# A change to a kernel

A Trainium2 kernel in raw Bass. Each change is traced through the code before it is run; then its result is given, and at the end why.

## The inputs

From the reference program:

~~~python
kernel_name = 'mk_gnn_resnorm_d4_gnn_r32_dc1c43'
~~~

The reference program's inputs, by name, type and shape:

~~~text
x: float32 [3125, 32]
src: int32 [53125]
dst: int32 [53125]
edge_attr_2: float32 [53125, 2]
L0_gnn_W_gat: float32 [32, 128]
L0_gnn_attn_l: float32 [4, 32]
L0_gnn_attn_r: float32 [4, 32]
L0_gnn_W_ih: float32 [96, 128]
L0_gnn_W_hh: float32 [96, 32]
L0_gnn_b_ih: float32 [96]
L0_gnn_b_hh: float32 [96]
L1_gnn_lambda_max: float32 [1]
L1_gnn_cheb_W: float32 [96, 32]
L1_gnn_cheb_b: float32 [32]
L1_gnn_src_W: float32 [32, 32]
L1_gnn_src_b: float32 [32]
L1_gnn_dst_W: float32 [32, 32]
L1_gnn_dst_b: float32 [32]
L1_gnn_attn: float32 [1, 32]
L2_gnn_weight: float32 [4, 4, 32, 32]
L3_gnn_beta: float32 [1]
~~~

## The kernel

This version passes the check below. Parts that the changes do not touch are left out, as marked.

~~~python
from contextlib import ExitStack
import concourse.bass as bass
from concourse import mybir
F32 = mybir.dt.float32
I32 = mybir.dt.int32
BF16 = mybir.dt.bfloat16
F16 = mybir.dt.float16
U16 = mybir.dt.uint16
ALU = mybir.AluOpType
ACT = mybir.ActivationFunctionType
X_AXIS = mybir.AxisListType.X
BIG = 1.0e30
# ... lines 13 to 16 left out
class Count:
    def __init__(self, n=0):
        self.n = n
        self.reg = None
        self.per = 0
    def up(self, k=1):
        self.n += k
        return self.at()
    def at(self, ahead=0):
        if self.reg is None:
            return self.n + ahead
        return self.reg * self.per + (self.n + ahead)
    def enter(self, reg, per):
        self.reg, self.per, self.first = reg, per, self.n
    def leave(self, turns):
        assert self.n - self.first == self.per, (self.n - self.first, self.per)
        self.n = self.first + self.per * turns
        self.reg = None
def gnn_kernel(nc, x, src, dst, edge_attr, W_gat, attn_l, attn_r, W_ih, W_hh, b_ih, b_hh,
# ... lines 36 to 38 left out
    H = attn_l.shape[0]
    P = 128
    NP = 125
    J = N // NP
    T = E // NP
    L = 25
    CH = T // L
    TURNS = (CH - 5) // 2
    HG = D + 1
    C0 = H * HG + H
    C1 = HG + 1
    W0 = D + 2 * H
    KV, KU = weight.shape[1], weight.shape[0]
    K2 = KU * KV
    CELLS = KU - 1
    CORNERS = 4
    YROW = CELLS * CELLS * CORNERS * D
    assert K2 * D == 512 and KU == KV == 4 and L == J and H * D == P
    assert N == NP * J and E == NP * T and T == CH * L and CH == 2 * TURNS + 5
# ... lines 58 to 62 left out
    SPLINE_ORDER = [("transpose", 0), ("product", 0), ("transpose", 1)] + \
        [step for g in range(2, last + 1) for step in (("transpose", g), ("product", g - 1))] + [("product", last)]
    MID = N // 2
    assert MID <= 2048
    BANK = 512
    LS = 5
    SLOTS = L // LS
# ... lines 70 to 75 stand in the diff
    PAD = 4
    ROUND = float(1 << 23)
    SLOT = 16
    with ExitStack() as ctx:
        def sb(name, shape, dt=F32):
            return ctx.enter_context(nc.sbuf_tensor(name, shape, dt))
        def sem(name):
            return ctx.enter_context(nc.semaphore(name))
# ... lines 84 to 93 left out
        starts4_dram = dram("starts4_dram", (P * T, H))
# ... lines 95 to 99 left out
        same = sb("same", [NP, T])
# ... lines 101 to 119 left out
        rows = sb("rows", [P, 2, L * W0])
        scan = sb("scan", [P, 2, L * C0])
        edges_d = sb("edges_d", [P, T * D])
# ... lines 123 to 146 left out
        first_row = sb("first_row", [P, W0])
# ... lines 148 to 153 left out
        lot_i = sb("lot_i", [P, LOTS], I32)
        lot_f = sb("lot_f", [NP, LOTS])
# ... lines 156 to 163 left out
        w_lr = sb("w_lr", [D, 2 * H])
# ... lines 165 to 176 left out
        ps = ctx.enter_context(nc.psum_tensor("ps", [P, 8, 512], F32))
# ... lines 178 to 186 left out
        vec_done = sem("vec_done")
# ... lines 188 to 195 left out
        cells_made = sem("cells_made")
        products_stored = [sem("products_stored0"), sem("products_stored1")]
        table_stored = sem("table_stored")
# ... lines 199 to 205 stand in the diff
        src_loaded = sem("src_loaded")
        rows_in = [sem("rows_in0"), sem("rows_in1")]
        srcT_made = sem("srcT_made")
# ... lines 209 to 213 left out
        last_hot_ready = sem("last_hot_ready")
        last_hot_begun = sem("last_hot_begun")
        rows_gathered = sem("rows_gathered")
# ... lines 217 to 235 left out
        def chunks(eng, counts, step, between=None):
            before = [c.n for c, per in counts]
            step(0, 0, 0)
            step(1, 1, L)
            if between:
                between()
            counts = [(c, c.n - n if per is None else per) for (c, per), n in zip(counts, before)]
            with eng.Fori(0, TURNS) as turn:
                for c, per in counts:
                    c.enter(turn, per)
                step(2, 0, turn * (2 * L) + 2 * L)
                step(3, 1, turn * (2 * L) + 3 * L)
            for c, per in counts:
                c.leave(TURNS)
            for k in range(CH - 3, CH):
                step(k, k % 2, k * L)
        PASSES = {
            "gat": (tab0_dram, W0, scan0_dram, C0, H),
            "cheb0": (tab_cheb_dram[0], D, scanD_dram, D, 0),
            "cheb1": (tab_cheb_dram[1], D, scanD_dram, D, 0),
            "gatv2": (tab_fsrc_dram, D, scan1_dram, C1, 1),
# ... lines 257 to 263 stand in the diff
            return nodes16[:, :].bitcast(BF16)[:, 0:3 * J * w].rearrange("p (i c) -> p i c", i=3)
        def flat2(t):
            return t[0:NP, :, :].rearrange("p a b -> p (a b)")
        def source_hots(name):
            if name == "gat":
                lots = [flat2(agg), flat2(aggn), flat2(work), flat2(work2)]
            elif name in ("cheb0", "cheb1"):
                lots = [edges_d[0:NP, :]]
            else:
                lots = [flat2(agg), flat2(aggn), smallT[0:NP, :], scan[0:NP, 0, L * C1:], scan[0:NP, 1, L * C1:]]
            n = PE_COLS[name] * NP + PAD
            cut = [a.bitcast(BF16)[:, i * n:(i + 1) * n] for a in lots for i in range(2 * a.shape[1] // n)]
# ... lines 276 to 281 stand in the diff
            return range(cut, n) if half else range(0, cut)
        def scan_views(name):
            C = max(PASSES[name][4], 0) * HG or D
            free = edges_d[0:NP, T * H:] if name == "gat" else bigT[0:NP, :]
            z = [free[:, b * C * L:(b + 1) * C * L].rearrange("p (c t) -> p c t", t=L) for b in range(2)]
            return z, free[:, 2 * C * L:3 * C * L].rearrange("p (c t) -> p c t", t=L), C
        staged = edges_d[:, 0:2 * LS * YROW].rearrange("p (b j c) -> p b j c", b=2, j=LS)
        slots = edges_d[:, 0:SLOTS * LS * CORNERS * D].rearrange("p (s c) -> p s c", s=SLOTS)
        at = 2 * LS * YROW
        basis = edges_d[0:NP, at:at + T * CORNERS].rearrange("p (t k) -> p t k", k=CORNERS)
# ... lines 292 to 297 left out
        def lay(t, at, count):
            return [t.bitcast(BF16)[0:NP, at + i * NA:at + i * NA + N] for i in range(count)]
        hots = [lay(scan[:, :, :].rearrange("p b c -> p (b c)"), 0, 4) + lay(bigT[:, :], 0, 1),
                lay(edges_d[:, :], 2 * SLOTS * LS * CORNERS * D, LS)]
        lot_hots = [h[:, 0:LS * LOTS * NP].rearrange("p (t l c) -> p t l c", t=LS, l=LOTS) for h in hots[0]]
        picked = [h[:, 0:LS * PICKS * 3 * D].rearrange("p (t k c) -> p t k c", t=LS, k=PICKS) for h in hots[1]]
        assert LS * PICKS * 3 * D <= N == LS * LOTS * NP and PICKS * 3 * D <= BANK
        assert 2 * SLOTS * LS * CORNERS * D + LS * NA <= 2 * at
        with nc.Block() as block:
            @block.sync
            def _(sp):
                vec_sync, scanned = Count(), Count()
                lambda_max_row = lambda_max.partition_broadcast(NP)
                sp.dma_start(dst_i[:, :], dst_grid).then_inc(graph_loaded, SLOT)
                sp.dma_start(src_f[:, :].bitcast(I32), src_grid).then_inc(weights_loaded, SLOT)
                sp.dma_start(X[:, :, :].rearrange("p j c -> p (j c)"), nodes(x)).then_inc(x_loaded, SLOT)
# ... lines 314 to 331 left out
                ]:
                    if a is lambda_max_row:
                        sp.wait_ge(tails_cleared, 1)
                        sp.dma_start(src_i[0:NP, :], src_grid).then_inc(src_loaded, SLOT)
                    sp.dma_start(t, a).then_inc(weights_loaded, SLOT)
                for u in range(KU):
                    sp.dma_start(w_spl[:, u * KV:(u + 1) * KV, :], weight[u].rearrange("v f o -> f v o"))\
                        .then_inc(weights_loaded, SLOT)
                sp.wait_ge(scan_cleared, 1)
                sp.dma_start(starts4_dram.rearrange("(p t) c -> p (t c)", t=T), scan[:, 0, 0:T * H])\
                    .then_inc(starts4_cleared, SLOT)
                def store_table(a, t):
                    sp.wait_ge(vec_for_sync, vec_sync.up())
                    sp.dma_start(nodes(a), t).then_inc(table_stored, SLOT)
                def load_edges(a, width, lots):
                    sp.wait_ge(scattered, lots * SLOT)
                    flat = a.rearrange("(p t) c -> p (t c)", t=T)
                    for i, (t0, t1) in enumerate(FILLS):
                        sp.dma_start(edges_d[:, t0 * width:t1 * width], flat[:, t0 * width:t1 * width])\
                            .then_inc(edges_in[i], SLOT)
                def clear_starts():
                    sp.wait_ge(dst_rows_in[J // LS - 1], LS * SLOT)
                    whole = scan[:, :, :].rearrange("p b c -> p (b c)")
                    flat = starts32_dram.rearrange("(p t) c -> p (t c)", t=T)
                    for a in range(0, T * D, 2 * L * C0):
                        sp.dma_start(flat[:, a:a + 2 * L * C0], whole).then_inc(starts32_cleared, SLOT)
                hots_n = Count()
                def run_pass(name, between=None):
# ... lines 360 to 373 stand in the diff
                        if name == "gat" and k == 0:
                            clear_starts()
                        if k >= 2:
                            store(b, t0 - 2 * L)
                    def store(b, t0):
# ... lines 379 to 384 stand in the diff
                    store(1, (CH - 2) * L)
                    store(0, (CH - 1) * L)
                tabf = tab[:, :, :].rearrange("p j c -> p (j c)")
                scatf = scat[:, :, :].rearrange("p j c -> p (j c)")
                sp.wait_ge(srcT_ready, 1)
                TP = T // 5
                sp.dma_start(srcT_dram.rearrange("(i t) p -> t i p", t=TP),
                             src16[0:TP, 0, 0:5 * NP].rearrange("t (i p) -> t i p", i=5)).then_inc(srcT_stored, SLOT)
                store_table(tab0_dram, tabf[:, :])
                sp.wait_ge(srcT_stored, SLOT)
                run_pass("gat", lambda: load_edges(starts4_dram, H, J))
# ... lines 396 to 401 left out
                run_pass("gatv2", lambda: load_edges(starts32_dram, D, 2 * J + 3))
# ... lines 403 to 408 left out
                for g in range(J // LS):
                    sp.wait_ge(group_copied, tile_at[(g + 1) * LS - 1])
                    sp.dma_start(tab_y_dram.rearrange("(p j r) c -> p j (r c)", j=J, r=CELLS * CELLS)
# ... lines 412 to 415 left out
                run_pass("agnn", lambda: load_edges(starts32_dram, D, 3 * J + 4))
                for j in range(0, J, LS):
                    sp.wait_ge(vec_for_sync, vec_sync.up())
                    sp.dma_start(nodes(out)[:, j * D:(j + LS) * D], X[:, j:j + LS, :].rearrange("p j c -> p (j c)"))\
                        .then_inc(out_stored, SLOT)
                sp.wait_ge(out_stored, SLOT * (J // LS))
                for b in range(2):
                    sp.wait_ge(scan_stored[b], len(ORDER) * SLOT * ((CH + 1 - b) // 2))
                sp.wait_ge(table_stored, 7 * SLOT)
                sp.wait_ge(scattered, (3 * J + len(ORDER)) * SLOT)
            @block.gpsimd
            def _(pool):
                vec_pool, used = Count(), Count()
# ... lines 429 to 440 left out
                pool.iota(lot_i[:, :], [[1, LOTS]], base=0, channel_multiplier=LOTS).then_inc(consts_made, 1)
# ... lines 442 to 450 left out
                for i, (t, value) in enumerate((
# ... lines 452 to 466 left out
                def run_pass(name):
                    table, width, scan_dram, C, heads = PASSES[name]
                    n = ORDER.index(name)
# ... lines 470 to 476 stand in the diff
                    for b in range(2):
                        pool.wait_ge(scan_stored[b], stored[b].up(SLOT * ((CH + 1 - b) // 2)))
                    gather(local[:, 0:C], scan_dram, mend_get_i[:, 0:1], local_in)
                    pool.wait_ge(vec_for_pool, vec_pool.up())
                    scatter(scan_dram, mend_put_i[:, 0:1], mended[:, 0:C], E - 1)
                    pool.wait_ge(scattered, put.at())
# ... lines 483 to 485 left out
                for j in range(J):
                    gather(edges_d[:, j * T:(j + 1) * T].bitcast(I32), dst_grid, row_of[:, j:j + 1],
                           dst_rows_in[j // LS])
                pool.wait_ge(table_stored, tables.up(SLOT))
                gather(first_row[:, 0:W0], tab0_dram, first_i[:, 0:1], first_in)
                pool.wait_ge(vec_for_pool, vec_pool.up())
                pool.wait_ge(starts4_cleared, SLOT)
                scatter_starts(starts4_dram, H)
                pool.wait_ge(src_loaded, SLOT)
                run_pass("gat")
# ... lines 496 to 501 left out
                gather(first_row[:, 0:D], tab_fdst_dram, first_i[:, 0:1], first_in)
                run_pass("gatv2")
                pool.iota(nodes16[:, 0:LOTS * NP], [[1, LOTS], [LOTS, NP]], base=0, channel_multiplier=0,
# ... lines 505 to 508 left out
                for n in range(CH * SLOTS):
# ... lines 510 to 517 left out
                gather(first_row[:, 0:D], tab_xn_dram, first_i[:, 0:1], first_in)
                run_pass("agnn")
            @block.tensor
            def _(pe):
                operand, group, copied = Count(), Count(), Count()
                def in_groups(product, groups=GROUPS):
                    for tiles in groups:
# ... lines 525 to 527 left out
                        for a, j in enumerate(tiles):
                            ins = product(ps[:, n % 2, :], a, j)
# ... lines 530 to 533 left out
                def tile_T(t, j):
                    return t[:, j * NP:(j + 1) * NP]
                hots_n, halves = Count(), Count()
# ... lines 537 to 549 stand in the diff
                                        ins = pe.matmul(columns_ps[:, i, 0:PICKS * w],
                                                        hots_[b][lot][:, i * NP:i * NP + P],
                                                        parts_[:, part, at:at + PICKS * w],
# ... lines 553 to 558 stand in the diff
                    gather_rows(name)
                    if heads == 0:
                        pe.wait_ge(rows_turned, (ORDER.index(name) + 1) * CH)
                        pe.matmul(ps[0:NP, 6, 0:C], carry_qp[:, :], scan[0:NP, 0, (L - 1) * C:L * C],
# ... lines 563 to 565 left out
                    for h in range(heads):
                        ins = pe.matmul(ps[0:NP, 6, h * NP:(h + 1) * NP], ones[0:NP, 0:NP], diag[:, h, :],
# ... lines 568 to 570 left out
                    for h in range(heads):
                        ins = pe.transpose(ps[0:NP, 7, h * NP:(h + 1) * NP], cross[:, h * NP:(h + 1) * NP],
# ... lines 573 to 575 left out
                    for h in range(heads):
                        at = (L - 1) * C + h * HG
                        ins = pe.matmul(ps[0:NP, 6, h * HG:(h + 1) * HG], crossT[:, h, :],
                                        scan[0:NP, 0, at:at + HG], start=True, stop=True)
                    ins.then_inc(pe_for_vec, 1)
                def sum_into_sources():
                    picked_n = Count()
                    def turn_of(begin, end):
                        for c in range(SLOTS):
                            pe.wait_ge(slot_picked, picked_n.up())
                            for t in range(LS):
                                for lot in range(LOTS):
                                    ins = pe.matmul(ps[0:NP, lot, 0:PICKS * 3 * D], lot_hots[c][:, t, lot, :],
# ... lines 589 to 593 left out
                    with pe.Fori(0, CH - 2) as turn:
                        picked_n.enter(turn, SLOTS)
                        turn_of(False, False)
                    picked_n.leave(CH - 2)
# ... lines 598 to 600 left out
                pe.matmul(ps[0:NP, 4, 0:NP], ones[0:NP, 0:NP], diag[:, 0, :], start=True, stop=True)
                pe.matmul(ps[0:NP, 4, NP:2 * NP], ones[0:NP, 0:NP], diag[:, 1, :], start=True, stop=True)\
                    .then_inc(pe_for_vec, 1)
                pe.wait_ge(weights_loaded, SLOT * (18 + KU))
                pe.transpose(ps[:, 2, 0:3 * D], w_ih[:, :], ident[0:3 * D, 0:3 * D])
                pe.transpose(ps[:, 2, 3 * D:4 * D], w_gat[:, :], ident[0:D, 0:D])
                pe.transpose(ps[0:D, 3, 0:3 * D], w_hh[:, :], ident[0:3 * D, 0:3 * D]).then_inc(pe_for_vec, 1)
# ... lines 608 to 670 left out
                mend("agnn")
            @block.scalar
            def _(act):
                group, arg, value = Count(), Count(), Count()
                def copy_groups(place, source, func=ACT.Copy, groups=GROUPS):
                    for tiles in groups:
                        bank = ps[:, group.n % 2, :]
# ... lines 678 to 684 left out
                def columns(tiles):
                    return slice(tiles[0] * NP, (tiles[-1] + 1) * NP)
                scanned, stored = Count(), [Count(), Count()]
                gathered = [Count(), Count()]
                filled, taken, dve_hots, last_hots = Count(), Count(), Count(), Count()
                def last_hot(k, b, name):
                    if k >= CH:
                        return
                    hot = source_hots(name)[b][LOTS - 1]
                    act.wait_ge(source_hots_ready, dve_hots.up())
                    nc.scalar.activation(hot, src16[0:NP, b, 0:PE_COLS[name] * NP + PAD], ACT.Square,
                                         bias=last_lot_neg[:, 0:1]).then_inc(last_hot_begun, 1)
                    act.wait_ge(last_hot_begun, last_hots.up())
                    nc.scalar.activation(hot, hot, ACT.Relu, bias=1.0, scale=-1.0).then_inc(last_hot_ready, 1)
                def turn_rows(k, b, C, z):
                    act.wait_ge(chunk_scanned, scanned.up())
                    if stored[b].n or k >= 2:
                        act.wait_ge(scan_stored[b], stored[b].at())
                    stored[b].up(SLOT)
                    rows_ = scan[0:NP, b, 0:L * C].rearrange("p (t c) -> p t c", c=C)
                    n = z.shape[1]
                    return rows_[:, :, 0:n], z.rearrange("p c t -> p t c"), rows_[:, :, n:C]
# ... lines 707 to 716 stand in the diff
                        nc.scalar.activation(z[b][:, at:at + D, :], r[:, :, 0:D].rearrange("p t f -> p f t"),
                                             ACT.Copy).then_inc(rows_flipped, 1)
                        apply(ACT.Exp, rw[:, b, :, 0:heads, :])
                        act.wait_ge(act_for_vec, value.at())
                        nc.scalar.activation(
                            keep.rearrange("p (h g) t -> p h g t", g=HG)[:, :, :, 1:L],
                            rw[:, b, 0, 0:heads, 1:L].unsqueeze(2).broadcast_to([NP, heads, HG, L - 1]),
                            ACT.Copy).then_inc(keep_ready, 1)
                        last_hot(k + 2, b, name)
                        to, of, maxima = turn_rows(k, b, C, z[b])
# ... lines 727 to 734 stand in the diff
                    for k in range(2):
                        last_hot(k, k, name)
                    def step(k, b, t0):
                        act.wait_ge(rows_in[b], gathered[b].up(SLOT * (L - PE_COLS[name])))
                        act.wait_ge(rows_filled, filled.up())
                        taken.up(2)
                        nc.scalar.activation(z[b], rows[0:NP, b, 0:L * D].rearrange("p (t c) -> p c t", c=D),
                                             ACT.Copy).then_inc(rows_used, 1)
                        act.wait_ge(vec_for_act, arg.up())
                        nc.scalar.activation(keep[:, :, 1:L],
                                             samec[:, b, 1:L].unsqueeze(1).broadcast_to([NP, D, L - 1]),
                                             ACT.Copy).then_inc(act_for_vec, 1)
                        value.up()
                        last_hot(k + 2, b, name)
                        to, of, _ = turn_rows(k, b, D, z[b])
                        nc.scalar.activation(to, of, ACT.Copy).then_inc(rows_turned, 1)
                    chunks(act, [(arg, 2), (value, 2), (scanned, 2), (stored[0], SLOT), (stored[1], SLOT),
                                 (gathered[0], None), (gathered[1], None), (filled, 2), (taken, 4), (dve_hots, 2), (last_hots, 2)], step)
                def layer_norm():
                    apply(ACT.Sqrt, nodew[:, 7, :])
                copy_groups(lambda tiles: smallT[0:D, columns(tiles)], lambda bank, n: bank[0:D, 0:n * NP])
                apply(ACT.Sqrt, nodew[:, 4, :])
                act.wait_ge(starts32_cleared, SLOT * (T * D // (2 * L * C0)))
                softmax_pass("gat")
                for group_ in GROUPS:
                    copy_groups(lambda tiles: bigT[:, columns(tiles)], lambda bank, n: bank[:, 0:n * NP],
# ... lines 761 to 771 left out
                for group_ in GROUPS:
                    copy_groups(lambda tiles: bigT[0:3 * D, columns(tiles)], lambda bank, n: bank[0:3 * D, 0:n * NP],
                                groups=[group_])
                    copy_groups(lambda tiles: smallT[0:D, columns(tiles)], lambda bank, n: bank[0:D, 0:n * NP],
# ... lines 776 to 779 left out
                softmax_pass("gatv2")
                blocks_n = 0
                for what, g in SPLINE_ORDER:
# ... lines 783 to 790 left out
                    for j in tiles:
# ... lines 792 to 795 left out
                        to = staged[0:NP, lot % 2, j % LS, :].rearrange("p (v u a b c) -> p v u a b c", v=CELLS, u=CELLS,
# ... lines 797 to 810 left out
                with act.Fori(0, CH - 1) as turn:
                    slots_n.enter(turn, SLOTS)
                    high_parts()
                slots_n.leave(CH - 1)
                layer_norm()
                apply(ACT.Sqrt, nodew[:, 7, :])
                softmax_pass("agnn")
# ... lines 818 to 821 left out
            def _(vec):
                own = Count()
                pe_n, group_n, act_n = Count(), Count(), Count()
                gathered = [Count(), Count()]
                scanned = Count()
                edges_n, first_n, local_n, agg_n = Count(), Count(), Count(), Count()
# ... lines 828 to 834 left out
                halves = Count()
                src16_n = [Count(), Count()]
                making = {"lot": LOTS - 1}
                def start_hots(k, b, name):
                    making.update(lot=0 if k < CH else LOTS - 1, b=b, hots=source_hots(name)[b],
                                  n=PE_COLS[name] * NP + PAD)
                    if k < CH:
                        vec.wait_ge(src16_in[b], src16_n[b].up(SLOT))
                def more_hots(count=1):
                    for lot in range(making["lot"], min(making["lot"] + count, LOTS - 1)):
                        ins = vec.tensor_scalar(making["hots"][lot], src16[0:NP, making["b"], 0:making["n"]],
                                                lot_f[:, lot:lot + 1], None, ALU.is_equal)
                        if lot == LOTS - 2:
                            ins.then_inc(source_hots_ready, 1)
                        making["lot"] = lot + 1
                def make_picks(k, b, t0, name):
                    n = PE_COLS[name]
                    if k < CH:
# ... lines 853 to 864 stand in the diff
                            settle()
                        vec.memset(idle[:, half * 8 + pick:half * 8 + pick + 1], 0.0)
                        ins = vec.copy_predicated(to[:, cols[0]:cols[-1] + 1, 0:w],
                                                  over(picks[:, b, pick, cols[0]:cols[-1] + 1], w),
                                                  columns_ps[0:NP, cols[0]:cols[-1] + 1, pick * w:(pick + 1) * w])
                        if pick < PICKS - 1:
                            ins.then_inc(vec_done, 1)
                    ins.then_inc(half_taken, 1)
                def settle():
                    more_hots()
                    vec.wait_ge(vec_done, own.up())
# ... lines 876 to 878 left out
                vec.memset(rows[0:NP, :, :], 0.0)
                vec.memset(same[:, 0:1], 0.0).then_inc(vec_done, 1)
# ... lines 881 to 892 left out
                vec.tensor_tensor(same[:, 1:T], dst_i[:, 1:T], dst_i[:, 0:T - 1], ALU.is_equal)
                vec.wait_ge(pe_for_vec, pe_n.up())
                firsts, lasts = ps[0:NP, 4, 0:NP], ps[0:NP, 4, NP:2 * NP]
# ... lines 896 to 899 left out
                upto = edges_d[0:NP, 0:J * NP].rearrange("p (j q) -> p j q", j=J)
# ... lines 901 to 959 left out
                vec.tensor_copy(src16[0:TP, 0, 0:4 * NP], ps[0:TP, 6, 0:4 * NP])
                vec.tensor_copy(src16[0:TP, 0, 4 * NP:5 * NP], ps[0:TP, 7, 0:NP]).then_inc(srcT_ready, 1)
                vec.wait_ge(x_loaded, SLOT)
                vec.wait_ge(pe_for_vec, pe_n.up())
                lr = ps[0:NP, 3, 0:J * 2 * H].rearrange("p (j c) -> p j c", j=J)
                vec.tensor_copy(tab[0:NP, :, 0:D], X[:, :, :])
                vec.tensor_copy(scat[0:NP, :, 0:H], lr[:, :, H:2 * H])
# ... lines 967 to 977 left out
                for j in range(J):
                    if j % LS == 0:
                        vec.wait_ge(dst_rows_in[j // LS], LS * SLOT)
                    there = edges_d[0:NP, j * T:(j + 1) * T]
# ... lines 982 to 990 left out
                vec.tensor_copy(nodew[:, PREV, 0:1], ps[0:NP, 4, 2 * NP:2 * NP + 1]).then_inc(vec_done, 1)
# ... lines 992 to 1003 left out
                vec.tensor_copy(start_i[0:NP, :], per_node(TMP)).then_inc(vec_for_pool, 1)
                vec.wait_ge(act_for_vec, act_n.up())
# ... lines 1006 to 1025 stand in the diff
                    rest = rest.rearrange("p (j c) -> p j c", j=J)
                    high, mid, low = (table_parts(name)[:, i, :].rearrange("p (j c) -> p j c", j=J)
                                      for i in range(3))
# ... lines 1029 to 1033 left out
                    vec.tensor_copy(mid, rest).then_inc(vec_done, 1)
                    settle()
                    vec.tensor_tensor(rest, rest, mid, ALU.subtract).then_inc(vec_done, 1)
# ... lines 1037 to 1046 stand in the diff
                    vec.memset(z[1][:, :, L - 1:L], 0.0)
                    vec.memset(keep[:, :, 0:1], 0.0)
                    vec.memset(mrun[:, 1, :, L:L + 1], -BIG).then_inc(vec_done, 1)
                    settle()
                def scan_chunk(z, keep, b):
                    width = min(z[b].shape[1], HG)
                    for c in range(0, z[b].shape[1], width):
                        flat = z[b][:, c:c + width, :].rearrange("p c t -> p (c t)")
                        ins = vec.tensor_tensor_scan(flat, keep[:, c:c + width, :].rearrange("p c t -> p (c t)"), flat,
                                                     0.0, ALU.mult, ALU.add)
                    ins.then_inc(chunk_scanned, 1)
                    scanned.up()
                def softmax_pass(name, logits, fill_width, fill_at):
# ... lines 1060 to 1070 stand in the diff
                        make_picks(k + 1, 1 - b, t0 + L, name)
                        vec.wait_ge(half_taken, halves.at())
                        vec.tensor_scalar(brk[:, :], same[:, bass.ds(t0, L)], -1.0, BIG, ALU.add, ALU.mult)
                        logits(r, t0)
# ... lines 1075 to 1088 left out
                        more_hots(LOTS)
                        vec.wait_ge(act_for_vec, act_n.up())
                        w = rw[:, b, 1, 0:heads, :]
                        vec.wait_ge(rows_flipped, flipped.up())
# ... lines 1093 to 1099 left out
                        used.up()
                        if scanned.n:
                            vec.wait_ge(chunk_scanned, scanned.at())
# ... lines 1103 to 1106 left out
                                                           ALU.mult, ALU.add)
                        ins.then_inc(vec_done, 1)
                        settle()
# ... lines 1110 to 1117 stand in the diff
                    ins.then_inc(vec_for_pe, 1)
                    cr = cross[:, 0:heads * NP].rearrange("p (h q) -> p h q", h=heads)
                    ps6 = ps[0:NP, 6, 0:heads * NP].rearrange("p (h q) -> p h q", h=heads)
# ... lines 1121 to 1137 left out
                    vec.wait_ge(act_for_vec, act_n.up())
# ... lines 1139 to 1144 left out
                    vec.tensor_copy(crossT[:, 0:heads, :],
                                    ps[0:NP, 7, 0:heads * NP].rearrange("p (h q) -> p h q", h=heads))\
                        .then_inc(vec_for_pe, 1)
                    vec.wait_ge(pe_for_vec, pe_n.up())
                    vec.tensor_tensor(mended[0:NP, 0:heads * HG], mended[0:NP, 0:heads * HG],
                                      ps[0:NP, 6, 0:heads * HG], ALU.add).then_inc(vec_for_pool, 1)
                    agg_n.up(LS * SLOT)
                def block_in(m):
                    vec.wait_ge(agg_in[m], agg_n.at())
                def finish_sums():
                    vec.wait_ge(pe_for_vec, pe_n.up())
                    vec.wait_ge(local_in, local_n.up(SLOT))
                    vec.tensor_tensor(mended[0:NP, 0:D], local[0:NP, 0:D], ps[0:NP, 6, 0:D], ALU.add)\
                        .then_inc(vec_for_pool, 1)
                    agg_n.up(LS * SLOT)
                def sum_pass(name):
                    z, keep, n = scan_views(name)
                    start_scans(name)
                    vec.wait_ge(rows_used, used.at())
                    take_half(0, 0, 0, name)
                    def step(k, b, t0):
                        vec.tensor_scalar(samec[:, b, :], same[:, bass.ds(t0, L)], 1.0, None, ALU.mult)\
                            .then_inc(vec_for_act, 1)
                        gathered[b].up(SLOT * (L - PE_COLS[name]))
                        vec.wait_ge(rows_gathered, halves.at(1))
                        start_hots(k + 2, b, name)
                        take_half(k, b, 1, name)
                        vec.wait_ge(half_taken, halves.at())
                        vec.memset(idle[:, 15:16], 0.0).then_inc(rows_filled, 1)
                        used.up()
                        make_picks(k + 1, 1 - b, t0 + L, name)
                        more_hots(LOTS)
                        vec.wait_ge(act_for_vec, act_n.up())
                        vec.wait_ge(chunk_scanned, scanned.at())
                        vec.scalar_tensor_tensor(z[b][:, :, 0], z[1 - b][:, :, L - 1], samec[:, b, 0:1],
                                                 z[b][:, :, 0], ALU.mult, ALU.add).then_inc(vec_done, 1)
                        settle()
                        scan_chunk(z, keep, b)
                        vec.wait_ge(rows_used, used.at(-1))
                        take_half(k + 1, 1 - b, 0, name)
# ... lines 1185 to 1197 left out
                def layer_norm(ready=vec_done, js=ALL):
# ... lines 1199 to 1211 left out
                    vec.wait_ge(act_for_vec, act_n.up())
# ... lines 1213 to 1217 left out
                used, kept, flipped = Count(), Count(), Count()
# ... lines 1219 to 1221 left out
                def gat_logits(r, t0):
                    ed = edges_d[0:NP, bass.ds(t0 * H, L * H)].rearrange("p (t h) -> p h t", h=H)
# ... lines 1224 to 1236 left out
                vec.wait_ge(act_for_vec, act_n.up())
# ... lines 1238 to 1242 left out
                vec.wait_ge(act_for_vec, act_n.up())
# ... lines 1244 to 1250 left out
                vec.wait_ge(act_for_vec, act_n.up())
# ... lines 1252 to 1289 left out
                def gatv2_logits(r, t0):
                    ed = edges_d[0:NP, bass.ds(t0 * D, L * D)].rearrange("p (t c) -> p t c", c=D)
                    vec.tensor_tensor(prod[:, :, :], r, ed, ALU.add).then_inc(vec_done, 1)
# ... lines 1293 to 1340 left out
                for b in range(2):
                    vec.wait_ge(scan_stored[b], len(ORDER[:-1]) * SLOT * ((CH + 1 - b) // 2))
                slot_n = [Count() for c in range(SLOTS)]
                def spline_turn(t0, first):
                    if not first:
                        vec.wait_ge(slot_picked, summed.at())
# ... lines 1347 to 1352 left out
                    for c in range(SLOTS):
# ... lines 1354 to 1363 left out
                        if not first:
                            vec.wait_ge(slot_summed, summed.at(-SLOTS))
# ... lines 1366 to 1375 left out
                        vec.wait_ge(high_made, slots_n.at())
# ... lines 1377 to 1399 left out
                vec.wait_ge(slot_summed, CH * SLOTS)
# ... lines 1401 to 1414 left out
                vec.wait_ge(act_for_vec, act_n.up())
# ... lines 1416 to 1430 left out
                def agnn_logits(r, t0):
                    ed = edges_d[0:NP, bass.ds(t0 * D, L * D)].rearrange("p (t c) -> p t c", c=D)
                    vec.tensor_tensor(prod[:, :, :], r[:, :, 0:D], ed, ALU.mult).then_inc(vec_done, 1)
# ... lines 1434 to 1440 left out
                for m, js in enumerate(BLOCK_OF):
# ... lines 1442 to 1455 left out
                    vec.wait_ge(act_for_vec, act_n.up())
# ... lines 1457 to 1499 left out
~~~

## The check

Each version is built for the chip and then run in the instruction-level simulator with its race detector on. The run must end, and the outputs must be finite and agree with the reference within bounds. A version can fail by a data race, a semaphore race, a deadlock, NaN or inf, wrong values, a read of memory that it has not written, or a refusal by the build. The simulator fills memory that was never written with NaN and refuses most reads of bytes that still belong to an earlier tile. The race detector takes semaphore waits and drains, with what follows from them, as order. Queue order serves between TensorE's matmuls and transposes, except in the row-tile case below; on another engine it does not order a compute instruction's write after an earlier compute instruction's read, whatever the distance. It also counts as data races, when nothing orders them, two engines on one PSUM bank and 32-partition quadrant, reads included; two matmuls from different row tiles of one tiling mode into one bank and quadrant; and two Pool instructions in which different Q7 cores both read or both write the same 16 partitions, the cores being counted from each operand's start partition. A wait on an engine's compute instruction covers its earlier compute instructions. Most reads of SBUF or PSUM bytes last written under another tensor's name are refused, padding included.

## Change 1, to the kernel above

~~~diff
--- before.py
+++ after.py
@@ -70,6 +70,7 @@
     BLOCKS = J // LS
     PE_COLS = {"gat": 12, "cheb0": 14, "cheb1": 14, "gatv2": 14, "agnn": 14}
     PE_MOST = max(PE_COLS.values())
+    LEAD = {name: min(PE_COLS[name], L - PE_COLS[name]) for name in ("gat", "gatv2", "agnn")}
     LOTS = 5
     PICKS = 5
     assert J == LOTS * PICKS and all(n % 2 == 0 and n <= 16 for n in PE_COLS.values())
@@ -199,7 +200,7 @@
         dst_rows_in = [sem(f"dst_rows_in{i}") for i in range(5)]
         scattered = sem("scattered")
         first_in = sem("first_in")
-        edges_in = [sem("edges_in0"), sem("edges_in1")]
+        edges_in = [sem("edges_in0"), sem("edges_in1"), sem("edges_in2")]
         local_in = sem("local_in")
         agg_in = [sem(f"agg_in{m}") for m in range(J // LS)]
         block_ready = sem("block_ready")
@@ -257,7 +258,7 @@
             "agnn": (tab_x3_dram, HG, scan1_dram, C1, 1),
         }
         ORDER = list(PASSES)
-        FILLS = [(0, T // 2), (T // 2, T)]
+        FILLS = [(0, 3 * L), (3 * L, 9 * L), (9 * L, T)]
         GATHERED = {name: HG if name == "agnn" else D + H if name == "gat" else D for name in PASSES}
         def table_parts(name):
             w = GATHERED[name]
@@ -276,6 +277,12 @@
             assert len(cut) >= 2 * LOTS
             return [cut[0:LOTS], cut[LOTS:2 * LOTS]]
         columns_ps = ps[:, :, :].rearrange("p b c -> p (b c)").rearrange("p (i c) -> p i c", c=256)
+        def lead_columns(name, half):
+            n = LEAD[name]
+            cut = PE_COLS[name] // 4 * 2
+            return range(cut, n) if half else range(0, cut)
+        def row_gathers(name, k):
+            return range(LEAD[name] if k == 0 and name in LEAD else 0, L - PE_COLS[name])
         def half_columns(name, half):
             n = PE_COLS[name]
             cut = n // 4 * 2
@@ -360,14 +367,19 @@
                     table, width, scan_dram, C, heads = PASSES[name]
                     grid = scan_dram.rearrange("(p t) c -> p (t c)", t=T)
                     def load_sources(k, b, t0):
-                        if hots_n.n and k == 0:
+                        if k >= 2 or name in LEAD:
+                            if hots_n.n:
+                                sp.wait_ge(last_hot_ready, hots_n.at(-1))
+                        elif k == 0:
                             sp.wait_ge(last_hot_ready, hots_n.at())
-                        if k >= 2:
-                            sp.wait_ge(last_hot_ready, hots_n.at(-1))
                         hots_n.up()
                         n = PE_COLS[name]
                         sp.dma_start(src16[:, b, 0:n * NP], srcT_dram[bass.ds(t0 + L - n, n), :]
                                      .rearrange("t p -> (t p)").partition_broadcast(P)).then_inc(src16_in[b], SLOT)
+                    def load_lead():
+                        if hots_n.n:
+                            sp.wait_ge(last_hot_ready, hots_n.at())
+                        load_sources(0, 1, PE_COLS[name] - L)
                     def step(k, b, t0):
                         if k < CH - 1:
                             load_sources(k + 1, 1 - b, t0 + L)
@@ -379,6 +391,8 @@
                         sp.wait_ge(rows_turned, scanned.up())
                         sp.dma_start(grid[:, bass.ds(t0 * C, L * C)], scan[:, b, 0:L * C])\
                             .then_inc(scan_stored[b], SLOT)
+                    if name in LEAD:
+                        load_lead()
                     load_sources(0, 0, 0)
                     chunks(sp, [(scanned, 2), (hots_n, 2)], step,
                            between)
@@ -470,7 +484,7 @@
                     for k in range(CH):
                         if k >= 2:
                             pool.wait_ge(rows_used, used.up())
-                        for t in range(L - PE_COLS[name]):
+                        for t in row_gathers(name, k):
                             gather(rows[:, k % 2, t * width:(t + 1) * width], table,
                                    src_i[:, k * L + t:k * L + t + 1], rows_in[k % 2])
                     used.up(2)
@@ -537,13 +551,13 @@
                 def gather_rows(name):
                     w = GATHERED[name]
                     hots_, parts_ = source_hots(name), table_parts(name)
-                    def step(k, b, t0):
+                    def step(k, b, t0, columns=half_columns):
                         pe.wait_ge(last_hot_ready, hots_n.up())
                         for half in range(2):
                             halves.up()
                             if halves.n > 2 or k >= 2:
                                 pe.wait_ge(half_taken, halves.at(-2))
-                            for i in half_columns(name, half):
+                            for i in columns(name, half):
                                 for lot in range(LOTS):
                                     for part in range(3):
                                         at = lot * PICKS * w
@@ -553,6 +567,8 @@
                                                         start=(lot == 0 and part == 0),
                                                         stop=(lot == LOTS - 1 and part == 2))
                             ins.then_inc(rows_gathered, 1)
+                    if name in LEAD:
+                        step(0, 1, 0, lead_columns)
                     chunks(pe, [(hots_n, 2), (halves, 4)], step)
                 def mend(name):
                     table, width, scan_dram, C, heads = PASSES[name]
@@ -707,10 +723,12 @@
                 def softmax_pass(name):
                     table, width, scan_dram, C, heads = PASSES[name]
                     z, keep, n = scan_views(name)
-                    for k in range(2):
-                        last_hot(k, k, name)
+                    for k, b in ((0, 1), (0, 0), (1, 1)):
+                        last_hot(k, b, name)
+                    taken.up(2)
                     def step(k, b, t0):
-                        act.wait_ge(rows_in[b], gathered[b].up(SLOT * (L - PE_COLS[name])))
+                        if row_gathers(name, k):
+                            act.wait_ge(rows_in[b], gathered[b].up(SLOT * len(row_gathers(name, k))))
                         act.wait_ge(half_taken, taken.up(2))
                         r = rows[0:NP, b, 0:L * width].rearrange("p (t w) -> p t w", w=width)
                         at = (heads - 1) * HG
@@ -727,8 +745,9 @@
                         nc.scalar.activation(maxima, mrun[:, b, 0:heads, 1:L + 1].rearrange("p h t -> p t h"),
                                              ACT.Copy)
                         nc.scalar.activation(to, of, ACT.Copy).then_inc(rows_turned, 1)
+                    per = SLOT * (L - PE_COLS[name])
                     chunks(act, [(arg, 2), (value, 2), (scanned, 2), (stored[0], SLOT), (stored[1], SLOT),
-                                 (gathered[0], None), (gathered[1], None), (taken, 4), (dve_hots, 2), (last_hots, 2)], step)
+                                 (gathered[0], per), (gathered[1], per), (taken, 4), (dve_hots, 2), (last_hots, 2)], step)
                     apply(ACT.Exp, cross[:, 0:heads * NP + heads])
                 def sum_pass(name):
                     z, keep, n = scan_views(name)
@@ -853,12 +872,14 @@
                         vec.tensor_scalar(picks[:, b, :, 0:n], pick_of[:, :, bass.ds(t0 + L - n, n)], 1.0, None,
                                           ALU.mult).then_inc(vec_done, 1)
                         settle()
-                def take_half(k, b, half, name):
+                def take_half(k, b, half, name, columns=half_columns, first=None, to_b=None):
                     if k >= CH:
                         return
                     width, w, n = PASSES[name][1], GATHERED[name], PE_COLS[name]
-                    cols = half_columns(name, half)
-                    to = rows[0:NP, b, (L - n) * width:L * width].rearrange("p (t c) -> p t c", c=width)
+                    cols = columns(name, half)
+                    first = L - n if first is None else first
+                    to = rows[0:NP, b if to_b is None else to_b, first * width:(first + n) * width]\
+                        .rearrange("p (t c) -> p t c", c=width)
                     vec.wait_ge(rows_gathered, halves.up())
                     for pick in range(PICKS):
                         if pick:
@@ -1006,20 +1027,35 @@
                 vec.reciprocal(per_node(DINV), per_node(DINV)).then_inc(vec_done, 1)
                 settle()
                 vec.tensor_tensor(per_node(DSOME), per_node(DINV), per_node(SOME), ALU.mult)
-                def fill_edges(width, at):
-                    ed = edges_d[0:NP, 0:T * width].rearrange("p (t c) -> p t c", c=width)
+                same_ps = ps[0:NP, 7, 0:T]
+                def edges_view(width):
+                    return edges_d[0:NP, 0:T * width].rearrange("p (t c) -> p t c", c=width)
+                def fill_edges(i, width, cs):
+                    ed, (t0, t1) = edges_view(width), FILLS[i]
+                    if cs[0] == 0:
+                        vec.wait_ge(edges_in[i], edges_n.at())
+                    for c in cs:
+                        ins = vec.tensor_tensor_scan(ed[:, t0:t1, c], same_ps[:, t0:t1], ed[:, t0:t1, c],
+                                                     ed[:, t0 - 1, c:c + 1] if i else 0.0, ALU.mult, ALU.add)
+                    ins.then_inc(vec_done, 1)
+                    settle()
+                def start_fill(width, at):
                     vec.wait_ge(first_in, first_n.up(SLOT))
                     edges_n.up(SLOT)
-                    for i, (t0, t1) in enumerate(FILLS):
-                        vec.wait_ge(edges_in[i], edges_n.at())
-                        if i == 0:
-                            vec.tensor_copy(ed[:, 0, :], first_row[0:NP, at:at + width]).then_inc(vec_done, 1)
-                            settle()
-                        for c in range(width):
-                            ins = vec.tensor_tensor_scan(ed[:, t0:t1, c], same[:, t0:t1], ed[:, t0:t1, c],
-                                                         ed[:, t0 - 1, c:c + 1] if i else 0.0, ALU.mult, ALU.add)
-                        ins.then_inc(vec_done, 1)
-                        settle()
+                    vec.wait_ge(edges_in[0], edges_n.at())
+                    vec.tensor_copy(edges_view(width)[:, 0, :], first_row[0:NP, at:at + width]).then_inc(vec_done, 1)
+                    settle()
+                    fill_edges(0, width, range(width))
+                    if width == H:
+                        for i in (1, 2):
+                            fill_edges(i, width, range(width))
+                def more_fill(k, width):
+                    if width == H:
+                        return
+                    for i, k0, k1 in ((1, 1, 3), (2, 4, 9)):
+                        if k0 <= k <= k1:
+                            n = k1 - k0 + 1
+                            fill_edges(i, width, range(width * (k - k0) // n, width * (k - k0 + 1) // n))
                 def begin_pass(name, table_, stores):
                     w = GATHERED[name]
                     rest = bigT[0:NP, 0:J * w] if name == "gat" else scan[0:NP, 1, 0:J * w]
@@ -1037,10 +1073,13 @@
                     settle()
                     vec.tensor_copy(low, rest).then_inc(vec_done, 1)
                     settle()
-                    for k in range(2):
-                        start_hots(k, k, name)
+                    for k, b in ((0, 1), (0, 0)) if name in LEAD else ((0, 0), (1, 1)):
+                        start_hots(k, b, name)
                         more_hots(LOTS)
-                    make_picks(0, 0, 0, name)
+                    if name in LEAD:
+                        make_picks(0, 1, PE_COLS[name] - L, name)
+                    else:
+                        make_picks(0, 0, 0, name)
                 HOT_COUNTS = [(halves, 4), (src16_n[0], SLOT), (src16_n[1], SLOT)]
                 def start_scans(name):
                     z, keep, n = scan_views(name)
@@ -1060,11 +1099,20 @@
                     table, width, scan_dram, C, heads = PASSES[name]
                     z, keep, n = scan_views(name)
                     start_scans(name)
+                    vec.tensor_copy(same_ps, same[:, :])
+                    take_half(0, 1, 0, name, lead_columns, 0, 0)
+                    vec.wait_ge(rows_gathered, halves.at(1))
+                    start_hots(1, 1, name)
+                    take_half(0, 1, 1, name, lead_columns, 0, 0)
+                    make_picks(0, 0, 0, name)
                     take_half(0, 0, 0, name)
-                    fill_edges(fill_width, fill_at)
+                    more_hots(LOTS)
+                    start_fill(fill_width, fill_at)
                     def step(k, b, t0):
                         r = rows[0:NP, b, 0:L * width].rearrange("p (t w) -> p t w", w=width)
-                        vec.wait_ge(rows_in[b], gathered[b].up(SLOT * (L - PE_COLS[name])))
+                        more_fill(k, fill_width)
+                        if row_gathers(name, k):
+                            vec.wait_ge(rows_in[b], gathered[b].up(SLOT * len(row_gathers(name, k))))
                         vec.wait_ge(rows_gathered, halves.at(1))
                         start_hots(k + 2, b, name)
                         take_half(k, b, 1, name)
@@ -1110,8 +1158,8 @@
                         vec.wait_ge(keep_ready, kept.up())
                         scan_chunk(z, keep, b)
                         take_half(k + 1, 1 - b, 0, name)
-                    chunks(vec, [(gathered[0], None), (gathered[1], None), (own, None), (act_n, 2),
-                                 (kept, 2), (used, 2), (flipped, 2), (scanned, 2)] + HOT_COUNTS, step)
+                    for k in range(CH):
+                        step(k, k % 2, k * L)
                     for h in range(heads):
                         ins = vec.tensor_scalar(diag[:, h, :], ident[0:NP, 0:NP], mrun[:, 0, h, L:L + 1], None,
                                                 ALU.mult)
~~~

### Trace

1. Hunks in order.
 - `LEAD` is new: gat min(12, 13) = 12, gatv2 and agnn min(14, 11) = 11.
 - `edges_in` grows to three semaphores.
 - `FILLS` becomes (0,75), (75,225), (225,T).
 - `lead_columns` and `row_gathers` are new.
 - Sync `load_sources` has new waits on `last_hot_ready`; `load_lead` adds a load into `src16[:, 1]`.
 - Pool gathers fewer rows at k = 0.
 - TensorE runs an extra lead step.
 - ScalarE runs three `last_hot` calls, shifts `taken`, and fixes the `gathered` period.
 - `take_half` gains `columns`, `first` and `to_b`.
 - The edge fill is split; `same_ps` is put in PSUM bank 7.
 - `begin_pass` builds the hots of the lead and chunk 0.
 - The VectorE softmax loop is unrolled.

2. Sizes. The clear loop `range(0, T * D, 2 * L * C0)` uses D = 32, H = 4, C0 = 4·33 + 4 = 136, so its stride is 6800. With T = 425 (CH = 17, odd as asserted), T·D = 13600 and the loop issues exactly two DMAs. That T is inferred from `T = E // NP` with 53125 edges and NP = 125; its value is not printed. `same_ps` takes 425 fp32 columns, inside the 512 of a bank.

3. Does the lead cover chunk 0? `load_sources(0, 1, PE_COLS[name] - L)` reads source rows from t0 + L − n = 0, so columns 0..n−1. For gat the lead gives t = 0..11, Pool gathers t = 12, and the regular product gives 13..24. For gatv2 it is 0..10 and then 11..24, with no gather. Every row is written once, and `if row_gathers(name, k)` skips the empty wait.

4. Bank 7 during a pass. `columns_ps` gives two columns i to a bank; i reaches 13, which is bank 6. `mend` writes bank 7 only after the pass, behind VectorE's `vec_for_pe`. The scan has one tensor input in PSUM (`same_ps`) and the other in SBUF; the Trainium skill allows a VectorE instruction one tensor input from PSUM. This closes.

5. Are the hots of buffer 1 overwritten while TensorE still reads them? Before `start_hots(1, 1, name)` VectorE executes `vec.wait_ge(rows_gathered, halves.at(1))`. After one lead half is taken, that value is the lead's second half. ScalarE's last lot follows through `source_hots_ready`. Closed by that wait.

6. `half_taken` counts. The lead adds two; ScalarE's `taken.up(2)` before the chunks makes step 0 wait for base + 4, that is the lead's two plus both halves of chunk 0. On VectorE the lead and `take_half(0, 0, 0)` give three, and step 0's half 1 the fourth. They agree.

7. Fill split. k = 1..3 handles c ranges 0–10, 10–21, 21–32 of fill 1, complete before chunk 3 reads t = 75. k = 4..9 handles fill 2, complete before chunk 9 reads t = 225. The carry `ed[:, t0 - 1, c]` is finished each time. `settle()` inside the fill finds no pending hots, since `more_hots(LOTS)` ran before.

8. Hot counts per LEAD pass. Sync loads 1 + CH, VectorE starts 2 + 1 + (CH − 2), ScalarE does 3 + (CH − 2), TensorE waits 1 + CH. All are CH + 1.

9. Now the new sync waits, run for gat, the first pass, with `hots_n` = 0. `load_lead()`: `hots_n.n` is 0, so no wait; the count becomes 1. `load_sources(0, 0, 0)`: name is in LEAD, waits for `hots_n.at(-1)` = 0, met; the count becomes 2. Then `step(0, 0, 0)` first calls `load_sources(1, 1, L)`. The branch `if k >= 2 or name in LEAD` is taken and sync waits for `last_hot_ready` ≥ 2 − 1 = 1. Before the change k = 1 had no wait at all.

10. Who raises `last_hot_ready` to 1, and can that happen here? The only printed increment is ScalarE's Relu in `last_hot`, which is called from the passes. The first of them on ScalarE is gat, and the line directly ahead is `act.wait_ge(starts32_cleared, SLOT * (T * D // (2 * L * C0)))`, followed by `softmax_pass("gat")`. So ScalarE must first see both DMA completions, 32.

11. Who raises `starts32_cleared`? `clear_starts()` on the sync queue, two DMAs, exactly the 32 awaited. It is called from sync's `step`, in the lines `if name == "gat" and k == 0:` / `clear_starts()`, which come after `load_sources(k + 1, 1 - b, t0 + L)` in the same step. Sync is therefore stopped at step 9's wait before it issues the clears.

12. Could another place break the loop? `load_edges` and all stores of the pass are later still on sync. `last_hot` has no printed caller ahead of `softmax_pass("gat")`, and nothing printed elsewhere increments `starts32_cleared`; the awaited count equals what `clear_starts` gives. The cycle is: sync waits for the lead's last hot, ScalarE waits for the clears, and the clears sit behind sync's wait. In the older order the first `last_hot_ready` wait of gat was for k = 2, issued in `step(1)`, after the clears.

13. Other engines pile up behind it. TensorE's lead step waits for `last_hot_ready`, VectorE's lead `take_half` waits for `rows_gathered`, and no later pass begins. For gatv2 and agnn the same waits would be harmless, as no clear stands between.

14. Forecast: the buffers and counts of the lead hold together, but in gat's first sync step the new wait meets ScalarE's wait on `starts32_cleared`. It depends on no timing, so every schedule stops there, before any output is produced. A deadlock is expected.

Verdict before the run: it deadlocks (chance of passing: 3 in 100).

### Result

The version deadlocked.

~~~text
DeadlockException: Deadlock detected!
simulate(): machine quiescent with 50 timeline(s) still parked — deadlock:
  core 0 I-14234: parked on SemWait { wait: SyncWait { sync_type: semaphore, id: 108, ant_name: Some("starts32_cleared"), wait_mode: sem_ge_imm, wait_value: Some(32), wait_reg: None }, receive_overhead_ns: 4 }
  core 0 I-15389: parked on SemWait { wait: SyncWait { sync_type: semaphore, id: 151, ant_name: Some("rows_gathered"), wait_mode: sem_ge_imm, wait_value: Some(1), wait_reg: None }, receive_overhead_ns: 7 }
  core 0 I-5582: parked on SemWait { wait: SyncWait { sync_type: semaphore, id: 149, ant_name: Some("last_hot_ready"), wait_mode: sem_ge_imm, wait_value: Some(1), wait_reg: None }, receive_overhead_ns: 29 }
[cut]
~~~

## Trying a fix

Steps 9 to 12 found it: ScalarE is parked on `starts32_cleared` at 32, while `last_hot_ready` at 1 is awaited by sync or TensorE's lead, and `rows_gathered` at 1 follows. `clear_starts()` must precede the new wait in sync's step 0. The message is cut.

~~~diff
--- before.py
+++ after.py
@@ -382,8 +382,8 @@
                         load_sources(0, 1, PE_COLS[name] - L)
                     def step(k, b, t0):
+                        if name == "gat" and k == 0:
+                            clear_starts()
                         if k < CH - 1:
                             load_sources(k + 1, 1 - b, t0 + L)
-                        if name == "gat" and k == 0:
-                            clear_starts()
                         if k >= 2:
                             store(b, t0 - 2 * L)
~~~

The clears now need only `dst_rows_in`, whose gathers precede Pool's pass, so ScalarE reaches 32 and makes the lead's last hot; sync's waits at 1 and then 2 are met before `load_edges`. The clears still read `scan` before ScalarE overwrites it. No count changes. The remaining risk is a fault in the lead, the bank 7 copy or the split fill, of which the lead and the split fill never ran to the end; their counts agree in the printed lines. Chance of passing: 79 in 100.

The patched version passed the check.

The run confirms that with `clear_starts()` ahead of `load_sources(k + 1, 1 - b, t0 + L)` every wait is met and the outputs agree; the patched version was not run on a chip. This cures the fault and keeps all of the change. It gives up issuing the chunk 1 load ahead of the clears in gat. The call could also stand before sync's `chunks`, after `load_sources(0, 0, 0)`.

## Why change 1 failed

A queue issues in order, so a wait holds back everything behind it; if the engine that must meet the wait needs one of those held items first, neither side can go on. The rule comes from the code and the message.

A chip would hang too (not run): the Trainium skill's page on debugging hangs names an unsatisfiable set of semaphore waits as a cause.

The trace in hindsight. The forecast was right, and steps 9 to 11 decided it.

Step 2 inferred T = 425. The wait value of 32 means a quotient of 2, and with that quotient the clear loop gives exactly two DMAs only at 13600 = 2 · 6800, so the result supports it. Step 12 rested partly on left-out lines, where another increment of either semaphore could have stood; the parked waits show that none came in time. The patched version's pass supports steps 3 to 8 in the simulator: the lead's buffers, the counts and the split fill stand there unchanged.

To carry over. When a change adds a semaphore wait to an in-order queue, or moves one earlier, list what that queue issues after it and check whether the engine that must meet the wait first needs one of those items, especially in the first pass, where one-time setup is issued inside the loop.
